# Normalised windowed attention with residual plus a top-two mixture of experts

A Trainium2 kernel in raw Bass, and a series of changes to it. Each change is traced through the code, then its result is given.

The kernel first loads 64 tiles of 128 tokens, normalises them into `xn`, transposes them into `xnT` and collects the gate logits in PSUM bank 4; `route` then picks two experts per token and computes a slot position for each pair. `attention` is a software pipeline over tiles: `qkv`, `qkt`, `load`, `scores`, `shift`, `scoresT`, `pv` and the `out_` steps of different tiles are queued in one iteration, with Q and K split into three bfloat16 parts that pass through the DRAM tensors `Dst`. It runs over blocks 0 to 11 while gpsimd scatters `xn` rows to `Xs`, then `experts` processes 71 slots of 256 rows, and the remaining blocks run while `combine` gathers the expert rows and stores the output. Every instruction goes into a per-engine list in `Queues`; a mark is a semaphore name with a count, and the only order between engines is a wait on such a mark. PSUM banks are handed on through the `bank` lists, and buffer slots through dictionaries of marks looked up with `get`.

## The inputs

The reference program's inputs, by name, type and shape:

~~~text
L0_attn_x: float32 [32, 256, 128]
L0_attn_Wqkv: float32 [384, 128]
L0_attn_Wproj: float32 [128, 128]
L0_attn_bproj: float32 [128]
L0_ffn_gate_w: float32 [8, 128]
L0_ffn_gate_b: float32 [8]
L0_ffn_w1: float32 [8, 128, 512]
L0_ffn_b1: float32 [8, 512]
L0_ffn_w2: float32 [8, 512, 128]
L0_ffn_b2: float32 [8, 128]
~~~

## The kernel

This version passes the check below.

~~~python
import concourse.bass as bass
from concourse import mybir
from contextlib import ExitStack
ENGINES = ("tensor", "vector", "scalar", "gpsimd", "sync")
class Queues:
    def __init__(self, sems):
        self.sems = sems
        self.count = {name: 0 for name in sems}
        self.lists = {e: [] for e in ENGINES}
        self.waited = {e: {} for e in ENGINES}
    def wait(self, eng, *marks):
        for mark in marks:
            if mark is None:
                continue
            name, value = mark
            if self.waited[eng].get(name, 0) < value:
                self.waited[eng][name] = value
                self.lists[eng].append(("wait", name, value))
    def put(self, eng, fn, *marks, inc=True):
        self.wait(eng, *marks)
        if not inc:
            self.lists[eng].append(("run", fn, None, 0))
            return None
        self.count[eng] += 1
        self.lists[eng].append(("run", fn, eng, 1))
        return (eng, self.count[eng])
    def dma(self, eng, sem, fn, *marks):
        self.wait(eng, *marks)
        self.count[sem] += 16
        self.lists[eng].append(("run", fn, sem, 16))
        return (sem, self.count[sem])
    def emit(self, name, eng):
        for what, *rest in self.lists[name]:
            if what == "wait":
                eng.wait_ge(self.sems[rest[0]], rest[1])
            else:
                fn, sem, n = rest
                ins = fn(eng)
                if sem is not None:
                    ins.then_inc(self.sems[sem], n)
def attention_moe_kernel(nc, x, wqkv, wproj, bproj, gate_w, gate_b, w1, b1, w2, b2, cf, cb, out):
    f32 = mybir.dt.float32
    bf16 = mybir.dt.bfloat16
    i32 = mybir.dt.int32
    ALU = mybir.AluOpType
    ACT = mybir.ActivationFunctionType
    AX = mybir.AxisListType
    P = 128
    NT = 64
    NB = 32
    NE = 8
    SL = 256
    NS = 64 + 7
    F = 512
    NEG = -3.0e38
    EPS = 1e-5
    SCALE = 8.0 ** -0.5
    NV = 6
    GRP = 8
    Dst = [nc.dram_tensor(f"stack_{i}", (2, 6, P, 256), bf16).ap() for i in range(3)]
    Xs = nc.dram_tensor("slots_x", (NS * SL, P), f32).ap()
    Ys = nc.dram_tensor("slots_y", (NS * SL, P), f32).ap()
    ctx = ExitStack()
    with ctx:
        def sb(name, shape, dt=f32):
            return ctx.enter_context(nc.sbuf_tensor(name, shape, dt))
        xr = sb("xr", [P, NT, P])
        xn = sb("xn", [P, NT, P])
        xnT = sb("xnT", [P, NT * P])
        wq_s = sb("wq_s", [P, 384])
        wp_s = sb("wp_s", [P, P])
        gw_s = sb("gw_s", [P, NE])
        bp_s = sb("bp_s", [P, P])
        gb_s = sb("gb_s", [P, NE])
        cf_s = sb("cf_s", [P, 128 + 1024 + 8 + NS])
        cb_s = sb("cb_s", [P, 7 * 128], bf16)
        identf = cf_s[:, 0:128]
        cosT = cf_s[:, 128:640].rearrange("p (t c) -> p t c", t=2)
        sinT = cf_s[:, 640:1152].rearrange("p (t c) -> p t c", t=2)
        iota8 = cf_s[:, 1152:1160]
        starts = cf_s[:, 1160:1160 + NS]
        identb = cb_s[:, 0:128]
        maskS = [cb_s[:, 128:256], cb_s[:, 256:384]]
        maskT = [cb_s[:, 384:512], cb_s[:, 512:640]]
        upper = cb_s[:, 640:768]
        onesb = cb_s[:, 768:896]
        bst = sb("bst", [P, 2, 6])
        mv = sb("mv", [P, NT, 2])
        nw = sb("nw", [P, 3, GRP])
        rs = sb("rs", [P, NT])
        ra = sb("ra", [P, 2, 256])
        rb = sb("rb", [P, 2, 256])
        rc = sb("rc", [P, 2, 256])
        sp = sb("sp", [P, 2, 2, 3, 256], bf16)
        r1 = sb("r1", [P, 2, 512])
        Qs = sb("Qs", [P, 3, 8 * 256], bf16)
        Ks = sb("Ks", [P, 3, 8 * 256], bf16)
        V = sb("V", [P, NV, 3, 16, 9])
        mx = sb("mx", [P, 2, 16])
        mr = sb("mr", [P, 2, 16])
        ms = sb("ms", [P, 2, 48], bf16)
        mT = sb("mT", [48, 2, P], bf16)
        PT = sb("PT", [P, 2, 1024])
        Os = sb("Os", [P, 2, 512])
        rd = sb("rd", [P, 2, 16])
        ys = sb("ys", [P, 2, P])
        yT = sb("yT", [P, 2, P])
        w1b = sb("w1b", [P, 2, F])
        w2b = sb("w2b", [P, 2, F])
        b1b = sb("b1b", [P, 2, 4])
        b2b = sb("b2b", [P, 2, P])
        xs = sb("xs", [P, 3, 2, P])
        xsT = sb("xsT", [P, 2, SL])
        hb = sb("hb", [P, 2, 4, SL])
        yb = sb("yb", [P, 2, 2, P])
        G = sb("G", [P, NT * NE])
        t1, t2 = w1b[:, 0, :], w1b[:, 1, :]
        tot, inc_ = w2b[:, 0, :], w2b[:, 1, :]
        zer = hb[:, 0, :, :].rearrange("p a b -> p (a b)")
        oh1 = hb[:, 1, 0:2, :].rearrange("p a b -> p (a b)")
        oh2 = hb[:, 1, 2:4, :].rearrange("p a b -> p (a b)")
        Mb = sb("Mb", [P, NT * NE], bf16)
        m1 = sb("m1", [P, NT])
        m2 = sb("m2", [P, NT])
        ix = sb("ix", [P, NT])
        pe_ = sb("pe_", [P, NT])
        pw = sb("pw", [P, 2, NT])
        pof = sb("pof", [P, 2, NT])
        pos = sb("pos", [P, 2, NT], i32)
        c8 = sb("c8", [P, 6, NE])
        ones8 = sb("ones8", [P, NT])
        te = sb("te", [P, 2, NS])
        tei = sb("tei", [P, NS], i32)
        g1 = sb("g1", [P, 2, 2, P])
        o1 = sb("o1", [P, 2, P])
        o2 = sb("o2", [P, 2, P])
        ps = ctx.enter_context(nc.psum_tensor("ps", [P, 8, 512], f32))
        names = list(ENGINES[:4]) + ["d_c", "d_xr"] + [f"d_x{g}" for g in range(NT // GRP)] \
            + ["d_z", "d_sc0", "d_sc1"] \
            + [f"d_w{i}" for i in range(3)] + [f"d_r{i}" for i in range(3)] + [f"d_m{i}" for i in range(2)] \
            + [f"d_e{i}" for i in range(3)] + [f"d_ew{i}" for i in range(2)] + [f"d_ey{i}" for i in range(2)] \
            + [f"d_g{i}" for i in range(2)] + [f"d_o{i}" for i in range(2)]
        sems = {n: ctx.enter_context(nc.semaphore("s_" + n)) for n in names}
        Q = Queues(sems)
        block = ctx.enter_context(nc.Block())
        bank = {b: [] for b in range(8)}
        def mm(o, l, r, start=True, stop=True, marks=(), inc=False):
            return Q.put("tensor", lambda e: e.matmul(o, l, r, start=start, stop=stop, skip_group_check=True),
                         *marks, inc=inc)
        def tr(o, i, ident, marks=(), inc=False):
            return Q.put("tensor", lambda e: e.transpose(o, i, ident), *marks, inc=inc)
        def act(o, i, f, marks=(), **kw):
            return Q.put("scalar", lambda e: e.activation(o, i, f, **kw), *marks)
        def tt(eng, o, a, b, op, *marks):
            return Q.put(eng, lambda e: e.tensor_tensor(o, a, b, op), *marks)
        def ts(eng, o, a, s1, s2, op0, op1, *marks):
            return Q.put(eng, lambda e: e.tensor_scalar(o, a, s1, s2, op0, op1), *marks)
        def ts1(eng, o, a, s1, op0, *marks):
            return Q.put(eng, lambda e: e.tensor_scalar(o, a, s1, None, op0), *marks)
        def stt(eng, o, a, s, b, op0, op1, *marks):
            return Q.put(eng, lambda e: e.scalar_tensor_tensor(out=o, in0=a, scalar=s, in1=b, op0=op0, op1=op1),
                         *marks)
        def cp(eng, o, i, *marks):
            return Q.put(eng, lambda e: e.tensor_copy(o, i), *marks)
        d_c = None
        for o, i in ((cf_s[:], cf), (cb_s[:], cb), (wq_s[:], wqkv), (wp_s[:], wproj), (gw_s[:], gate_w),
                     (bp_s[:], bproj.partition_broadcast(P)), (gb_s[:], gate_b.partition_broadcast(P))):
            d_c = Q.dma("scalar", "d_c", lambda e, o=o, i=i: e.dma_start(o, i))
        xv = x.rearrange("(t p) c -> p t c", p=P)
        d_x = [Q.dma("sync", f"d_x{g}", lambda e, g=g: e.dma_start(xr[:, g * GRP:(g + 1) * GRP, :],
                                                                xv[:, g * GRP:(g + 1) * GRP, :]))
               for g in range(NT // GRP)]
        k0 = Q.put("vector", lambda e: e.memset(zer[:], 0.0))
        vset = Q.put("gpsimd", lambda e: e.memset(V[:].rearrange("p a b h d -> p (a b h) d")[:, :, 8:9], 1.0))
        bank[4] = [Q.put("vector", lambda e: e.memset(ps[:, 4, :], 0.0))]
        k1 = Q.put("gpsimd", lambda e: e.memset(Ks[32:64, :, :], 1.0), vset)
        kset = Q.put("gpsimd", lambda e: e.memset(Ks[96:128, :, :], 1.0), k1)
        oset = Q.put("gpsimd", lambda e: e.memset(ones8[:], 1.0), kset)
        d_z = None
        NZ = NS * SL // 1024
        zv = Xs[0:NZ * 1024, :].rearrange("(n p j) c -> n p (j c)", p=P, j=8)
        for n in range(NZ):
            d_z = Q.dma("sync", "d_z", lambda e, n=n: e.dma_start(zv[n], zer[:]), k0)
        rem = NS * SL - NZ * 1024
        if rem:
            d_z = Q.dma("sync", "d_z", lambda e: e.dma_start(
                Xs[NZ * 1024:NS * SL, :].rearrange("(p j) c -> p (j c)", p=P), zer[:, 0:rem]), k0)
        xn_done, xr_done, xT_done = {}, {}, {}
        gate_done = None
        stat = {}
        for g in range(NT // GRP):
            us = range(g * GRP, (g + 1) * GRP)
            agg = None
            for u in us:
                a = Q.put("vector", lambda e, u=u: e.bn_stats(bst[:, u % 2, :], xr[:, u, :]),
                          d_x[g], stat.get(u - 2))
                agg = stat[u] = Q.put("vector", lambda e, u=u: e.bn_aggr(mv[:, u, :], bst[:, u % 2, :]), a)
            u0 = g * GRP
            var = mv[:, u0:u0 + GRP, 1]
            y, a_, b_ = nw[:, 0, :], nw[:, 1, :], rs[:, u0:u0 + GRP]
            k = ts1("vector", a_, var, EPS, ALU.add, agg)
            k = ts1("vector", y.bitcast(i32), a_.bitcast(i32), 1, ALU.logical_shift_right, k)
            k = ts("vector", b_.bitcast(i32), y.bitcast(i32), -1.0, float(0x5f3759df), ALU.mult, ALU.add, k)
            for it in range(4):
                k = tt("vector", y, b_, b_, ALU.mult, k)
                k = tt("vector", y, y, a_, ALU.mult, k)
                k = ts("vector", y, y, -0.5, 1.5, ALU.mult, ALU.add, k)
                k = tt("vector", b_, b_, y, ALU.mult, k)
            for u in us:
                eng = "vector" if u % 2 else "gpsimd"
                xn_done[u] = ts(eng, xn[:, u, :], xr[:, u, :], mv[:, u, 0:1], rs[:, u:u + 1],
                                ALU.subtract, ALU.mult, k)
            for u in us:
                xr_done[u] = tt("gpsimd", xr[:, u, :], xr[:, u, :], bp_s[:], ALU.add, xn_done[u], d_c)
            for q in range(GRP // 4):
                b = (g * (GRP // 4) + q) % 4
                for j in range(4):
                    u = u0 + 4 * q + j
                    k = tr(ps[:, b, j * P:(j + 1) * P], xn[:, u, :], identf, [xn_done[u], d_c, *bank[b]], inc=(j == 3))
                uu = u0 + 4 * q
                e = act(xnT[:, uu * P:(uu + 4) * P], ps[:, b, :], ACT.Copy, [k])
                bank[b] = [e]
                for j in range(4):
                    u = uu + j
                    xT_done[u] = e
                    gate_done = mm(ps[:, 4, u * NE:(u + 1) * NE], xnT[:, u * P:(u + 1) * P], gw_s[:],
                                   marks=[e, *bank[4]], inc=True)
        def b64(ap):
            return ap.unsqueeze(1).broadcast_to((P, NT, NE))
        def b8(ap):
            return ap.unsqueeze(2).broadcast_to((P, NT, NE))
        def v3(t):
            return t[:].rearrange("p (t e) -> p t e", e=NE)
        def route():
            nonlocal_bank = []
            k = Q.put("vector", lambda e: e.tensor_tensor(v3(G), ps[:, 4, :].rearrange("p (t e) -> p t e", e=NE),
                                                          b64(gb_s[:]), ALU.add), gate_done, d_c)
            bank[4] = [k]
            io = ts1("vector", c8[:, 5, :], iota8, -8.0, ALU.add)
            def pick(src, mtop, oh, k):
                k = Q.put("vector", lambda e: e.reduce_max(mtop[:], v3(src), AX.X), k)
                mk = k
                k = tt("vector", v3(t1), v3(src), b8(mtop[:]), ALU.is_equal, k)
                k = stt("vector", v3(t1), v3(t1), -8.0, b64(iota8), ALU.mult, ALU.add, k)
                k = Q.put("vector", lambda e: e.tensor_reduce(ix[:], v3(t1), AX.X, ALU.min), k)
                k = tt("vector", v3(oh), b64(c8[:, 5, :]), b8(ix[:]), ALU.is_equal, k, io)
                return k, mk
            k, _ = pick(G, m1, oh1, k)
            k = stt("vector", v3(t2), v3(oh1), NEG, v3(G), ALU.mult, ALU.add, k)
            k, mk = pick(t2, m2, oh2, k)
            kw = tt("vector", pe_[:], m2[:], m1[:], ALU.subtract, mk)
            kx = act(pe_[:], pe_[:], ACT.Exp, [kw])
            kM = tt("vector", Mb[:], oh1[:], oh2[:], ALU.add, k)
            kr = mm(ps[:, 5, :], upper, Mb[:], marks=[kM, *bank[5]], inc=True)
            kt = mm(ps[:, 6, :], onesb, Mb[:], marks=[*bank[6]], inc=True)
            k1_ = ts1("vector", m1[:], pe_[:], 1.0, ALU.add, kx, kw)
            k1_ = Q.put("vector", lambda e: e.reciprocal(pw[:, 0, :], m1[:]), k1_)
            kp = tt("vector", pw[:, 1, :], pe_[:], pw[:, 0, :], ALU.mult, k1_)
            k = cp("vector", tot[:], ps[:, 6, :], kt)
            bank[6] = [k]
            for ex in range(NE):
                ke = Q.put("vector", lambda e, ex=ex: e.tensor_tensor_scan(
                    v3(inc_)[:, :, ex], ones8[:], v3(tot)[:, :, ex], 0.0, ALU.mult, ALU.add), k, oset)
            k = ts1("vector", c8[:, 0, :], v3(inc_)[:, NT - 1, :], float(SL - 1), ALU.add, ke)
            k = cp("vector", c8[:, 1, :].bitcast(i32), c8[:, 0, :], k)
            k = ts1("vector", c8[:, 2, :].bitcast(i32), c8[:, 1, :].bitcast(i32), 8, ALU.logical_shift_right, k)
            k = ts1("vector", c8[:, 3, :], c8[:, 2, :].bitcast(i32), float(SL), ALU.mult, k)
            k = Q.put("vector", lambda e: e.tensor_tensor_scan(c8[:, 4, :], ones8[:, 0:NE], c8[:, 3, :], 0.0,
                                                              ALU.mult, ALU.add), k)
            kend = k
            k = tt("vector", c8[:, 0, :], c8[:, 4, :], c8[:, 3, :], ALU.subtract, k)
            k = tt("vector", t1[:], inc_[:], tot[:], ALU.subtract, k)
            k = tt("vector", t1[:], t1[:], ps[:, 5, :], ALU.add, k, kr)
            bank[5] = [k]
            k = tt("vector", v3(t1), v3(t1), b64(c8[:, 0, :]), ALU.add, k)
            kpos = k
            for n, oh in enumerate((oh1, oh2)):
                k = tt("vector", t2[:], t1[:], oh[:], ALU.mult, kpos, k)
                k = Q.put("vector", lambda e, n=n: e.reduce_sum(pof[:, n, :], v3(t2), AX.X), k)
            kpos = cp("vector", pos[:], pof[:], k)
            k = ts1("vector", te[:, 0, :], starts, c8[:, 4, 0:1], ALU.is_ge, kend)
            for ex in range(1, NE - 1):
                k = stt("vector", te[:, ex % 2, :], starts, c8[:, 4, ex:ex + 1], te[:, (ex - 1) % 2, :],
                        ALU.is_ge, ALU.add, k)
            kte = cp("vector", tei[:], te[:, (NE - 2) % 2, :], k)
            return kpos, kp, kte
        kpos, kp, kte = route()
        nsc = [0, 0]
        def scatter(u, n):
            i = (2 * u + n) % 2
            nsc[i] += 1
            return Q.dma("gpsimd", f"d_sc{i}", lambda e: e.indirect_dma_start(
                out=Xs, out_offset=bass.IndirectOffsetOnAxis(ap=pos[:, n, u:u + 1], axis=0),
                in_=xn[:, u, :], in_offset=None), kpos, d_z, xn_done[u])
        rope_done, qk_done, split_done, stw, stk, vdone = {}, {}, {}, {}, {}, {}
        mT_done, mload, exp_done, pv_done, st_done, red_done, os_done = {}, {}, {}, {}, {}, {}, {}
        msp, mx_done, att_done, s_done, trq = {}, {}, {}, {}, {}
        rbd, r1d, mrd, rcp, ysd, yTd, ph = {}, {}, {}, {}, {}, {}, {}
        def qkv(u):
            b, t = divmod(u, 2)
            c0 = u * P
            k = mm(ps[:, 5, 0:384], xnT[:, c0:c0 + P], wq_s[:], marks=[xT_done[u], d_c, *bank[5]], inc=(t == 0))
            if t == 1:
                k = mm(ps[:, 5, 384:512], xnT[:, c0 - 64:c0 + 64], wq_s[:, 256:384], inc=True)
            s = u % 2
            qk = ps[:, 5, 0:256].rearrange("p (a i r h) -> p a i r h", a=2, i=4, r=2)
            a = tt("vector", ra[:, s, :], ps[:, 5, 0:256], cosT[:, t, :], ALU.mult, k, rope_done.get(u - 2))
            bo = rb[:, s, :].rearrange("p (a r h) -> p a r h", a=8, r=2)
            so = sinT[:, t, :].rearrange("p (a r h) -> p a r h", a=8, r=2)
            qs = ps[:, 5, 0:256].rearrange("p (a r h) -> p a r h", a=8, r=2)
            b0 = tt("vector", bo[:, :, 0, :], qs[:, :, 1, :], so[:, :, 0, :], ALU.mult)
            b1_ = tt("vector", bo[:, :, 1, :], qs[:, :, 0, :], so[:, :, 1, :], ALU.mult)
            vb = b % NV
            if t == 0:
                v = act(V[:, vb, 0, :, 0:8], ps[:, 5, 256:384].rearrange("p (h d) -> p h d", d=8), ACT.Copy,
                        [k, vset, pv_done.get((2 * (b - NV) + 1, 1)), b1_])
            else:
                v = act(V[:, vb, 1:3, :, 0:8], ps[:, 5, 256:512].rearrange("p (a h d) -> p a h d", a=2, d=8),
                        ACT.Copy, [k, vset, b1_])
            vdone[u] = v
            bank[5] = [b1_, v]
            rope_done[u] = tt("gpsimd", rc[:, s, :], ra[:, s, :], rb[:, s, :], ALU.add, b1_, trq.get(u - 2))
            rbd[u] = b1_
        def qkt(b):
            for t in range(2):
                u = 2 * b + t
                for a in range(2):
                    k = tr(ps[:, 6, a * 256 + t * P:a * 256 + (t + 1) * P], rc[:, u % 2, a * P:(a + 1) * P], identf,
                           [rope_done[u], *bank[6]], inc=(a == 1))
                trq[u] = k
            s = b % 2
            hi = act(sp[:, s, :, 0, :], ps[:, 6, :].rearrange("p (a t) -> p a t", a=2), ACT.Copy,
                     [k, stw.get(b - 2)])
            r = tt("vector", r1[:, s, :].rearrange("p (a t) -> p a t", a=2),
                   ps[:, 6, :].rearrange("p (a t) -> p a t", a=2), sp[:, s, :, 0, :], ALU.subtract, hi,
                   split_done.get(b - 2))
            bank[6] = [r]
            rv = r1[:, s, :].rearrange("p (a t) -> p a t", a=2)
            mid = cp("gpsimd", sp[:, s, :, 1, :], rv, r, stw.get(b - 2))
            lo = tt("gpsimd", sp[:, s, :, 2, :], rv, sp[:, s, :, 1, :], ALU.subtract, mid)
            split_done[b] = lo
            D = Dst[b % 3]
            Dv = D.rearrange("a s c t -> a c s t")
            for a, (d0, n, s0) in ((0, (0, 3, 0)), (0, (3, 2, 0)), (0, (5, 1, 0))):
                stw[b] = Q.dma("sync", f"d_w{b % 3}", lambda e, d0=d0, n=n: e.dma_start(
                    Dv[0, :, d0:d0 + n, :], sp[:, s, 0, 0:n, :]), lo, stk.get(b - 3))
            for d0, n, s0 in ((0, 3, 0), (3, 2, 1), (5, 1, 2)):
                stw[b] = Q.dma("sync", f"d_w{b % 3}", lambda e, d0=d0, n=n, s0=s0: e.dma_start(
                    Dv[1, :, d0:d0 + n, :], sp[:, s, 1, s0:s0 + 1, :].broadcast_to((P, n, 256))))
        def load(b):
            s = b % 3
            D = Dst[b % 3]
            for a, T in ((0, Qs), (1, Ks)):
                Dv = D[a].rearrange("s (d h) t -> (s d) (h t)", h=16)
                for g in range(2):
                    stk[b] = Q.dma("sync", f"d_r{s}", lambda e, g=g, T=T, Dv=Dv: e.dma_start(
                        T[64 * g:64 * g + 48, s, :], Dv[:, g * 2048:(g + 1) * 2048]),
                        stw[b], kset, st_done.get((2 * (b - 3) + 1, 1)))
        def scores(u, g):
            b, t = divmod(u, 2)
            s = b % 3
            p0 = 64 * g
            for c in range(2):
                o = ps[:, c, :].rearrange("p (h k) -> p h k", h=4)
                mm(o, identb, maskS[t].unsqueeze(1).broadcast_to((P, 4, P)), True, False,
                   [*bank[c], d_c, stk[b]])
            for c in range(2):
                for h4 in range(4):
                    hh = 4 * c + h4
                    for blk in range(2):
                        j = 2 * t + blk
                        w0 = max(0, 64 * (j - 1))
                        k = mm(ps[64 * blk:64 * blk + 64, c, h4 * P:(h4 + 1) * P],
                               Qs[p0:p0 + 48, s, hh * 256 + 64 * j:hh * 256 + 64 * j + 64],
                               Ks[p0:p0 + 48, s, hh * 256 + w0:hh * 256 + w0 + P], False, True,
                               inc=(hh == 7 and blk == 1))
            m = Q.put("vector", lambda e: e.tensor_reduce(
                mx[:, u % 2, 8 * g:8 * g + 8], ps[:, 0:2, :].rearrange("p c (h k) -> p (c h) k", k=P), AX.X,
                ALU.max, negate=True), k, mrd.get(u - 2))
            bank[0] = bank[1] = [m]
            if g == 1:
                s2 = u % 2
                mv3 = ms[:, s2, :]
                h_ = cp("gpsimd", mv3[:, 0:16], mx[:, s2, :], m, mT_done.get(u - 2))
                r = tt("gpsimd", mr[:, s2, :], mx[:, s2, :], mv3[:, 0:16], ALU.subtract, h_, msp.get(u - 2))
                mrd[u] = r
                m_ = cp("gpsimd", mv3[:, 16:32], mr[:, s2, :], r)
                msp[u] = tt("gpsimd", mv3[:, 32:48], mr[:, s2, :], mv3[:, 16:32], ALU.subtract, m_)
        def shift(u):
            b, t = divmod(u, 2)
            s2 = u % 2
            pb = ps[0:48, 7, 0:64].bitcast(bf16)
            k = tr(pb, ms[:, s2, :], identb, [msp[u], *bank[7], d_c], inc=True)
            mT_done[u] = k
            c = act(mT[:, s2, :], pb, ACT.Copy, [k, mload.get(u - 2)])
            bank[7] = [c]
            for g in range(2):
                for part in range(3):
                    mload[u] = Q.dma("sync", f"d_m{s2}", lambda e, g=g, part=part: e.dma_start(
                        Qs[64 * g + 48 + part:64 * g + 49 + part, b % 3, :].rearrange(
                            "p (h t) -> p h t", h=8)[:, :, t * P:(t + 1) * P],
                        mT[16 * part + 8 * g:16 * part + 8 * g + 8, s2, :]),
                        c, st_done.get((2 * (b - 3) + 1, 1)))
        def scoresT(u, g):
            b, t = divmod(u, 2)
            s = b % 3
            p0 = 64 * g
            for c in range(2):
                o = ps[:, 2 + c, :].rearrange("p (h q) -> p h q", h=4)
                mm(o, identb, maskT[t].unsqueeze(1).broadcast_to((P, 4, P)), True, False,
                   [*bank[2 + c], mload[u], stk[b]])
            for c in range(2):
                for h4 in range(4):
                    hh = 4 * c + h4
                    wins = [(0, 0, P)] if t == 0 else [(64, 128, 64), (128, 192, 64)]
                    for w, q0, n in wins:
                        k = mm(ps[:, 2 + c, h4 * P + q0 - t * P:h4 * P + q0 - t * P + n],
                               Ks[p0:p0 + 51, s, hh * 256 + w:hh * 256 + w + P],
                               Qs[p0:p0 + 51, s, hh * 256 + q0:hh * 256 + q0 + n], False, True,
                               inc=(hh == 7 and (w, q0, n) == wins[-1]))
            st_done[(u, g)] = k
            i = (2 * u + g) % 2
            e = act(PT[:, i, :], ps[:, 2:4, :].rearrange("p c k -> p (c k)"), ACT.Exp,
                    [k, pv_done.get((u - 1, g))], scale=SCALE)
            bank[2] = bank[3] = [e]
            exp_done[(u, g)] = e
        def pv(u, g):
            b, t = divmod(u, 2)
            i = (2 * u + g) % 2
            vb = b % NV
            for hh in range(8):
                h = 8 * g + hh
                s_, j_ = divmod(h, 4)
                wins = [(0, 0, P)] if t == 0 else [(2, 0, 64), (1, 64, 64)]
                for w, q0, n in wins:
                    k = mm(ps[32 * j_:32 * j_ + 9, 4, s_ * P + q0:s_ * P + q0 + n],
                           V[:, vb, w, h, :], PT[:, i, hh * P + q0:hh * P + q0 + n],
                           marks=[exp_done[(u, g)], vdone[2 * b + t], *(bank[4] if g == 0 else [])],
                           inc=(hh == 7 and (w, q0, n) == wins[-1]))
            pv_done[(u, g)] = k
            if g == 1:
                os_done[u] = act(Os[:, u % 2, :], ps[:, 4, :], ACT.Copy, [k, rcp.get(u - 2)])
                bank[4] = [os_done[u]]
        def out_a(u):
            s = u % 2
            for j in range(4):
                k = tr(ps[:, 6, j * P:(j + 1) * P], Os[:, s, j * P:(j + 1) * P], identf, [os_done[u], *bank[6]],
                       inc=(j == 3))
            rcp[u] = k
            ov = ps[:, 6, :].rearrange("p (h d) -> p h d", d=32)
            r = Q.put("vector", lambda e: e.reciprocal(rd[:, s, :], ov[:, :, 8]), k, ysd.get(u - 2))
            ysd[u] = y = tt("vector", ys[:, s, :].rearrange("p (h d) -> p h d", d=8), ov[:, :, 0:8],
                            rd[:, s, :].unsqueeze(2).broadcast_to((P, 16, 8)), ALU.mult, r, yTd.get(u - 2))
            bank[6] = [y]
        def out_b(u):
            s = u % 2
            k = tr(ps[:, 7, 0:P], ys[:, s, :], identf, [ysd[u], *bank[7]], inc=True)
            yTd[u] = k
            c = act(yT[:, s, :], ps[:, 7, 0:P], ACT.Copy, [k, ph.get(u - 2)])
            bank[7] = [c]
        def out_c(u):
            s = u % 2
            c = bank[7]
            k = mm(ps[:, 7, 128:256], yT[:, s, :], wp_s[:], marks=[*c], inc=True)
            ph[u] = k
            att_done[u] = tt("vector", xr[:, u, :], ps[:, 7, 128:256], xr[:, u, :], ALU.add, k, xr_done[u])
            bank[7] = [att_done[u]]
        xsT_done, xs_ld, w_ld, gel, y_done, h_done, s1_done, s2_done, xt_pe = {}, {}, {}, {}, {}, {}, {}, {}, {}
        y_st = {}
        bankH = {"last": None}
        def eload(i, first):
            def loads(e):
                return e.dma_start(xs[:, i % 3, :, :], Xs[i * SL:(i + 1) * SL, :].rearrange("(s p) c -> p s c", p=P))
            xs_ld[i] = Q.dma("sync", f"d_e{i % 3}", loads, *first, xt_pe.get(i - 3))
        def wload(i):
            s = i % 2
            vals = {}
            def la(e):
                vals["e"] = e.value_load(tei[0:1, i:i + 1], min_val=0, max_val=NE - 1)
                return e.dma_start(w1b[:, s, :], w1[bass.ds(vals["e"], 1), :, :].rearrange("a p f -> p (a f)"))
            def lb(e):
                return e.dma_start(w2b[:, s, :], w2[bass.ds(vals["e"], 1), :, :].rearrange("a (p c) d -> p (a c d)", c=4))
            def lc(e):
                return e.dma_start(b1b[:, s, :], b1[bass.ds(vals["e"], 1), :].rearrange("a (p c) -> p (a c)", c=4))
            def ld(e):
                return e.dma_start(b2b[:, s, :], b2[bass.ds(vals["e"], 1), :].broadcast_to((P, P)))
            Q.dma("sync", f"d_ew{s}", la, kte, s1_done.get(i - 2))
            Q.dma("sync", f"d_ew{s}", lb, s2_done.get(i - 2))
            Q.dma("sync", f"d_ew{s}", lc, gel.get((i - 2, 3)))
            w_ld[i] = Q.dma("sync", f"d_ew{s}", ld, y_done.get(i - 2))
        def etr(i):
            s = i % 2
            bk = 6 + s
            for j in range(2):
                k = tr(ps[:, bk, j * P:(j + 1) * P], xs[:, i % 3, j, :], identf, [xs_ld[i], *bank[bk]], inc=(j == 1))
            xt_pe[i] = k
            xsT_done[i] = cp("vector", xsT[:, s, :], ps[:, bk, 0:SL], k, s1_done.get(i - 2))
            bank[bk] = [xsT_done[i]]
        def up(i):
            s = i % 2
            wv = w1b[:, s, :].rearrange("p (f c) -> p f c", c=4)
            for c in range(4):
                bk = 2 * s + c // 2
                o = ps[:, bk, (c % 2) * SL:(c % 2 + 1) * SL]
                k = mm(o, wv[:, :, c], xsT[:, s, :], marks=[w_ld[i], xsT_done[i], *(bank[bk] if c % 2 == 0 else [])],
                       inc=True)
                if c % 2 == 1:
                    for cc in (c - 1, c):
                        oo = ps[:, bk, (cc % 2) * SL:(cc % 2 + 1) * SL]
                        gel[(i, cc)] = act(hb[:, s, cc, :], oo, ACT.Gelu, [k, s2_done.get(i - 2)],
                                           bias=b1b[:, s, cc:cc + 1])
                    bank[bk] = [gel[(i, c)]]
            s1_done[i] = k
        def down(i):
            s = i % 2
            bk = 4 + s
            for j in range(2):
                for c in range(4):
                    k = mm(ps[:, bk, j * P:(j + 1) * P], hb[:, s, c, j * P:(j + 1) * P], w2b[:, s, c * P:(c + 1) * P],
                           c == 0, c == 3, marks=[gel[(i, 3)], *(bank[bk] if j == 0 and c == 0 else [])],
                           inc=(j == 1 and c == 3))
            s2_done[i] = k
            y_done[i] = tt("vector", yb[:, s, :, :], ps[:, bk, 0:SL].rearrange("p (j d) -> p j d", j=2),
                           b2b[:, s, :].unsqueeze(1).broadcast_to((P, 2, P)), ALU.add, k, y_st.get(i - 2))
            bank[bk] = [y_done[i]]
            y_st[i] = Q.dma("sync", f"d_ey{s}", lambda e: e.dma_start(
                Ys[i * SL:(i + 1) * SL, :].rearrange("(s p) c -> p s c", p=P), yb[:, s, :, :]), y_done[i])
        def experts(first):
            for i in range(min(2, NS)):
                eload(i, first)
                wload(i)
            etr(0)
            up(0)
            for i in range(NS):
                if i + 2 < NS:
                    eload(i + 2, first)
                if i + 1 < NS:
                    etr(i + 1)
                    up(i + 1)
                down(i)
                if i + 2 < NS:
                    wload(i + 2)
        comb, o_st, gat, o1d = {}, {}, {}, {}
        def combine(u):
            s = u % 2
            for n in range(2):
                gat[u] = Q.dma("gpsimd", f"d_g{s}", lambda e, n=n: e.indirect_dma_start(
                    out=g1[:, s, n, :], out_offset=None, in_=Ys,
                    in_offset=bass.IndirectOffsetOnAxis(ap=pos[:, n, u:u + 1], axis=0)),
                    y_st[NS - 1], y_st[NS - 2], comb.get(u - 2))
            k = stt("vector", o1[:, s, :], g1[:, s, 0, :], pw[:, 0, u:u + 1], xr[:, u, :], ALU.mult, ALU.add,
                    gat[u], att_done[u], kp, comb.get(u - 2))
            comb[u] = stt("vector", o2[:, s, :], g1[:, s, 1, :], pw[:, 1, u:u + 1], o1[:, s, :], ALU.mult, ALU.add,
                          k, o_st.get(u - 2))
            o_st[u] = Q.dma("sync", f"d_o{s}", lambda e: e.dma_start(out[u * P:(u + 1) * P, :], o2[:, s, :]), comb[u])
        def attention(b0, b1e, extra):
            u0, u1 = 2 * b0, 2 * b1e
            for n in range(u0 - 8, u1 + 2):
                def on(v):
                    return u0 <= v < u1
                if on(n + 2):
                    scores(n + 2, 0)
                if on(n):
                    scoresT(n, 0)
                if on(n - 1):
                    pv(n - 1, 1)
                if n % 2 == 0 and on(n + 6):
                    qkt((n + 6) // 2)
                if on(n + 8):
                    qkv(n + 8)
                if on(n + 2):
                    scores(n + 2, 1)
                if on(n - 1):
                    out_a(n - 1)
                if on(n):
                    scoresT(n, 1)
                    pv(n, 0)
                if on(n - 1):
                    out_b(n - 1)
                if on(n - 1):
                    out_c(n - 1)
                if on(n + 2):
                    shift(n + 2)
                if n % 2 == 0 and on(n + 4):
                    load((n + 4) // 2)
                extra(n)
        todo = [(u, n) for u in range(NT) for n in range(2)]
        last_sc = {}
        def do_scatter(n):
            for _ in range(4):
                if todo:
                    u, k = todo.pop(0)
                    last_sc[k] = scatter(u, k)
        SPLIT = 12
        attention(0, SPLIT, do_scatter)
        while todo:
            do_scatter(0)
        experts([last_sc[0], last_sc[1]])
        ready = list(range(NT))
        def do_combine(n):
            for _ in range(2):
                if ready and ready[0] in att_done and ready[0] < n - 1:
                    combine(ready.pop(0))
        attention(SPLIT, NB, do_combine)
        while ready:
            combine(ready.pop(0))
        Q.wait("sync", o_st[NT - 1], o_st[NT - 2])
        @block.sync
        def _(e):
            Q.emit("sync", e)
        @block.tensor
        def _(e):
            Q.emit("tensor", e)
        @block.vector
        def _(e):
            Q.emit("vector", e)
        @block.scalar
        def _(e):
            Q.emit("scalar", e)
        @block.gpsimd
        def _(e):
            Q.emit("gpsimd", e)
def _constants():
    import numpy as np
    import ml_dtypes
    half = 4
    inv = (1.0 / np.float32(10000.0) ** (np.arange(half, dtype=np.float32) / np.float32(half))).astype(np.float32)
    fr = (np.arange(256, dtype=np.float32)[:, None] * inv[None, :]).astype(np.float32)
    cos, sin = np.cos(fr).astype(np.float32), np.sin(fr).astype(np.float32)
    d = np.arange(8)
    sign = np.where(d % 2 == 0, -1.0, 1.0).astype(np.float32)
    C = np.repeat(cos[:, d // 2], 16, axis=1)
    S = np.repeat(sin[:, d // 2] * sign, 16, axis=1)
    C = np.concatenate([C, C], 1).reshape(2, 128, 256).transpose(1, 0, 2).reshape(128, 512)
    S = np.concatenate([S, S], 1).reshape(2, 128, 256).transpose(1, 0, 2).reshape(128, 512)
    one = np.ones((128, 1), np.float32)
    cf = np.concatenate([np.eye(128, dtype=np.float32), C, S, one * np.arange(8, dtype=np.float32),
                         one * (256.0 * np.arange(71, dtype=np.float32))], 1)
    bad = -3.0e38
    def allowed(q, k):
        return (k <= q) & (q - k <= 64)
    r = np.arange(128)
    mS, mT = [], []
    for t in range(2):
        q = (128 * t + r)[:, None]
        w0 = np.maximum(0, 64 * (2 * t + r // 64 - 1))[:, None]
        mS.append(np.where(allowed(q, w0 + r[None, :]), 0.0, bad))
        w = np.where(t == 0, 0, 64 * (2 * t + r // 64 - 1))[None, :]
        mT.append(np.where(allowed((128 * t + r)[None, :], w + r[:, None]), 0.0, bad))
    up = (r[:, None] < r[None, :]).astype(np.float32)
    cb = np.concatenate([np.eye(128), *mS, *mT, up, np.ones((128, 128))], 1).astype(ml_dtypes.bfloat16)
    return np.ascontiguousarray(cf.astype(np.float32)), np.ascontiguousarray(cb)
def kernel(**inputs):
    import numpy as _np
    import concourse.bacc as _bacc
    from concourse import mybir as _mybir
    from concourse.bass_utils import run_bass_kernel_spmd as _run
    g = {k: _np.asarray(v) for k, v in inputs.items()}
    wq = g["L0_attn_Wqkv"].reshape(3, 16, 8, 128)
    wq = _np.concatenate([wq[0].transpose(1, 0, 2).reshape(128, 128), wq[1].transpose(1, 0, 2).reshape(128, 128),
                          wq[2].reshape(128, 128)], 0).T
    cf, cb = _constants()
    arrays = {
        "x": g["L0_attn_x"].reshape(8192, 128), "wqkv": wq, "wproj": g["L0_attn_Wproj"].T,
        "bproj": g["L0_attn_bproj"], "gate_w": g["L0_ffn_gate_w"].T, "gate_b": g["L0_ffn_gate_b"],
        "w1": g["L0_ffn_w1"], "b1": g["L0_ffn_b1"], "w2": g["L0_ffn_w2"], "b2": g["L0_ffn_b2"], "cf": cf, "cb": cb}
    arrays = {"in_" + k: _np.ascontiguousarray(v) for k, v in arrays.items()}
    nc = _bacc.Bacc("TRN2", target_bir_lowering=False, num_devices=1)
    args = [nc.dram_tensor(k, a.shape, _mybir.dt.from_np(a.dtype), kind="ExternalInput").ap()
            for k, a in arrays.items()]
    o = nc.dram_tensor("out_0", (8192, 128), _mybir.dt.float32, kind="ExternalOutput").ap()
    attention_moe_kernel(nc, *args, o)
    r = _run(nc, [arrays], core_ids=[0])
    return r.results[0]["out_0"].reshape(32, 256, 128)
~~~

## The check

Each version is built for the chip and then run in the instruction-level simulator with its race detector on. The run must end, and the outputs must be finite and agree with the reference within bounds. A version can fail by a data race (a PSUM bank conflict among them), a semaphore race, a deadlock, NaN or inf, wrong values, a read of memory that it has not written, or a refusal by the build. The simulator fills memory that was never written with NaN and refuses most reads of bytes that still belong to an earlier tile.

## Change 1, to the kernel above

~~~diff
--- before.py
+++ after.py
@@ -88,6 +88,7 @@
         mv = sb("mv", [P, NT, 2])
         nw = sb("nw", [P, 3, GRP])
         rs = sb("rs", [P, NT])
+        zer = sb("zer", [P, 1024])
         ra = sb("ra", [P, 2, 256])
         rb = sb("rb", [P, 2, 256])
         rc = sb("rc", [P, 2, 256])
@@ -95,7 +96,7 @@
         r1 = sb("r1", [P, 2, 512])
         Qs = sb("Qs", [P, 3, 8 * 256], bf16)
         Ks = sb("Ks", [P, 3, 8 * 256], bf16)
-        V = sb("V", [P, NV, 3, 16, 9])
+        V = sb("V", [P, 4, 3, 16, 32])
         mx = sb("mx", [P, 2, 16])
         mr = sb("mr", [P, 2, 16])
         ms = sb("ms", [P, 2, 48], bf16)
~~~

The change allocates a separate `zer` buffer of 1024 floats per partition and reshapes `V` from `[P, NV, 3, 16, 9]` to `[P, 4, 3, 16, 32]`. Two things are to be checked: whether every slot `vb` that `qkv` and `pv` take of `V` lies inside its second dimension, and whether all the `sb` buffers together still fit in a partition of SBUF.

`NV = 6`, so `vb = b % NV` in `qkv` and `pv` runs over 0 to 5, while the new second dimension of `V` admits 0 to 3. Block 4 takes slot 4 and block 5 takes slot 5, both outside `V`. This is a fault, but `qkv` and `pv` are called only after every `sb` call has returned, so the question of space is met first.

The Trainium skill's page on SBUF gives 224 KiB per partition, of which 16 KiB are DMA-descriptor scratch, so about 208 KiB remain. In the kernel before the diff the buffers ahead of `hb` take 189676 bytes, 98304 of them for `xr`, `xn` and `xnT`. The new `zer` adds 4096. `V` grows from 6 * 3 * 16 * 9 * 4 = 10368 to 4 * 3 * 16 * 32 * 4 = 24576 bytes, which adds 14208.

That makes 207980 bytes before `hb = sb("hb", [P, 2, 4, SL])`, which needs 8192. The sum of 216172 exceeds the about 212,800 bytes that this leaves, so `hb` cannot be placed.

Verdict: the build refuses it.

Result: the version was refused by the build.

~~~text
AssertionError: ran out of SBUF while allocating tensor hb (dt.float32[128, 2, 4, 256]); need 8192B, have 4832B (base=224512, top=229344)
  line 673, in kernel: attention_moe_kernel(nc, *args, o)
  line 115, in attention_moe_kernel: hb = sb("hb", [P, 2, 4, SL])
  line 66, in sb: return ctx.enter_context(nc.sbuf_tensor(name, shape, dt))
~~~

## Change 2, to the kernel above

~~~diff
--- before.py
+++ after.py
@@ -163,13 +163,15 @@
         def cp(eng, o, i, *marks):
             return Q.put(eng, lambda e: e.tensor_copy(o, i), *marks)
         d_c = None
-        for o, i in ((cf_s[:], cf), (cb_s[:], cb), (wq_s[:], wqkv), (wp_s[:], wproj), (gw_s[:], gate_w),
+        cb_f = hb[:, 1, :, :].rearrange("p a b -> p (a b)")[:, 0:896]
+        for o, i in ((cf_s[:], cf), (cb_f, cb), (wq_s[:], wqkv), (wp_s[:], wproj), (gw_s[:], gate_w),
                      (bp_s[:], bproj.partition_broadcast(P)), (gb_s[:], gate_b.partition_broadcast(P))):
             d_c = Q.dma("scalar", "d_c", lambda e, o=o, i=i: e.dma_start(o, i))
         xv = x.rearrange("(t p) c -> p t c", p=P)
         d_x = [Q.dma("sync", f"d_x{g}", lambda e, g=g: e.dma_start(xr[:, g * GRP:(g + 1) * GRP, :],
                                                                 xv[:, g * GRP:(g + 1) * GRP, :]))
                for g in range(NT // GRP)]
+        d_b = Q.put("scalar", lambda e: e.activation(cb_s[:], cb_f, ACT.Copy), d_c)
         k0 = Q.put("vector", lambda e: e.memset(zer[:], 0.0))
         vset = Q.put("gpsimd", lambda e: e.memset(V[:].rearrange("p a b h d -> p (a b h) d")[:, :, 8:9], 1.0))
         bank[4] = [Q.put("vector", lambda e: e.memset(ps[:, 4, :], 0.0))]
@@ -243,7 +245,7 @@
                 k = tt("vector", v3(t1), v3(src), b8(mtop[:]), ALU.is_equal, k)
                 k = stt("vector", v3(t1), v3(t1), -8.0, b64(iota8), ALU.mult, ALU.add, k)
                 k = Q.put("vector", lambda e: e.tensor_reduce(ix[:], v3(t1), AX.X, ALU.min), k)
-                k = tt("vector", v3(oh), b64(c8[:, 5, :]), b8(ix[:]), ALU.is_equal, k, io)
+                k = tt("vector", v3(oh), b64(c8[:, 5, :]), b8(ix[:]), ALU.is_equal, k, io, d_b)
                 return k, mk
             k, _ = pick(G, m1, oh1, k)
             k = stt("vector", v3(t2), v3(oh1), NEG, v3(G), ALU.mult, ALU.add, k)
@@ -251,7 +253,7 @@
             kw = tt("vector", pe_[:], m2[:], m1[:], ALU.subtract, mk)
             kx = act(pe_[:], pe_[:], ACT.Exp, [kw])
             kM = tt("vector", Mb[:], oh1[:], oh2[:], ALU.add, k)
-            kr = mm(ps[:, 5, :], upper, Mb[:], marks=[kM, *bank[5]], inc=True)
+            kr = mm(ps[:, 5, :], upper, Mb[:], marks=[kM, d_b, *bank[5]], inc=True)
             kt = mm(ps[:, 6, :], onesb, Mb[:], marks=[*bank[6]], inc=True)
             k1_ = ts1("vector", m1[:], pe_[:], 1.0, ALU.add, kx, kw)
             k1_ = Q.put("vector", lambda e: e.reciprocal(pw[:, 0, :], m1[:]), k1_)
@@ -390,7 +392,7 @@
             b, t = divmod(u, 2)
             s2 = u % 2
             pb = ps[0:48, 7, 0:64].bitcast(bf16)
-            k = tr(pb, ms[:, s2, :], identb, [msp[u], *bank[7], d_c], inc=True)
+            k = tr(pb, ms[:, s2, :], identb, [msp[u], *bank[7], d_b], inc=True)
             mT_done[u] = k
             c = act(mT[:, s2, :], pb, ACT.Copy, [k, mload.get(u - 2)])
             bank[7] = [c]
@@ -622,7 +624,6 @@
             Q.emit("gpsimd", e)
 def _constants():
     import numpy as np
-    import ml_dtypes
     half = 4
     inv = (1.0 / np.float32(10000.0) ** (np.arange(half, dtype=np.float32) / np.float32(half))).astype(np.float32)
     fr = (np.arange(256, dtype=np.float32)[:, None] * inv[None, :]).astype(np.float32)
@@ -648,7 +649,7 @@
         w = np.where(t == 0, 0, 64 * (2 * t + r // 64 - 1))[None, :]
         mT.append(np.where(allowed((128 * t + r)[None, :], w + r[:, None]), 0.0, bad))
     up = (r[:, None] < r[None, :]).astype(np.float32)
-    cb = np.concatenate([np.eye(128), *mS, *mT, up, np.ones((128, 128))], 1).astype(ml_dtypes.bfloat16)
+    cb = np.concatenate([np.eye(128), *mS, *mT, up, np.ones((128, 128))], 1).astype(np.float32)
     return np.ascontiguousarray(cf.astype(np.float32)), np.ascontiguousarray(cb)
 def kernel(**inputs):
     import numpy as _np
~~~

The change passes `cb` as float32, loads it into `cb_f`, a view of `hb[:, 1]`, and casts it into `cb_s` on the scalar engine under the mark `d_b`. Two things are to be checked: whether every tensor-engine read of `cb_s`, including those in `scores` and `scoresT`, follows the cast, and whether the writes of `oh1` and `oh2` follow its read of `cb_f`.

`d_b` is the first `Q.put` on the scalar queue, so its mark is count 1 of the scalar semaphore. It waits for `d_c` at 112, the sum of seven loads at 16 each, so `cb_f` has landed. The gate matmuls on the tensor queue wait for `e`, a scalar instruction of count 2 or more; ScalarE is strict FIFO, so that count includes the cast. `route` adds `d_b` for `upper`, and `onesb` follows it. `scores`, `scoresT` and `shift` are queued after `route`, behind these waits, so `identb` and the masks are read after the cast although `scores` names `d_c` and not `d_b`.

`cb_f` covers 896 of the 1024 floats of `hb[:, 1]`; `oh1` is the first 512 of them and `oh2` the last 512. `pick` writes `oh1` on vector with `d_b` among its marks, and the write of `oh2` stands later on the same queue, behind the same wait. The memset `k0` touches only `hb[:, 0]`. The load is float32 to float32, so the DMA does not cast.

Verdict: it passes the check.

Result: the version passed the check.

## Change 3, to the kernel above

~~~diff
--- before.py
+++ after.py
@@ -163,7 +163,8 @@
         def cp(eng, o, i, *marks):
             return Q.put(eng, lambda e: e.tensor_copy(o, i), *marks)
         d_c = None
-        for o, i in ((cf_s[:], cf), (cb_s[:], cb), (wq_s[:], wqkv), (wp_s[:], wproj), (gw_s[:], gate_w),
+        cb_f = hb[:, 1, :, :].rearrange("p a b -> p (a b)")[:, 0:896]
+        for o, i in ((cf_s[:], cf), (cb_f, cb), (wq_s[:], wqkv), (wp_s[:], wproj), (gw_s[:], gate_w),
                      (bp_s[:], bproj.partition_broadcast(P)), (gb_s[:], gate_b.partition_broadcast(P))):
             d_c = Q.dma("scalar", "d_c", lambda e, o=o, i=i: e.dma_start(o, i))
         xv = x.rearrange("(t p) c -> p t c", p=P)
~~~

The change defines `cb_f` as a float32 view of `hb[:, 1]` and makes it, in place of `cb_s`, the destination of the load of `cb`. Two things are to be checked: whether `cb_s` is written before `identb`, the masks, `upper` and `onesb` are read from it, and whether the scalar queue may issue a DMA from bfloat16 `cb` to float32 `cb_f`.

The entry `(cb_s[:], cb)` in the load list was the write of `cb_s`; the entry is now `(cb_f, cb)`, so the constants go to `hb[:, 1]`. `identb`, `maskS`, `maskT`, `upper` and `onesb` are still slices of `cb_s`. The matmul with `upper` in `route` would therefore read memory that was never written. That fault needs the kernel to run.

`_constants` ends `cb` with `.astype(ml_dtypes.bfloat16)`, and `kernel` declares each input with `_mybir.dt.from_np(a.dtype)`, so the source is bfloat16. `hb` takes the default `dt=f32` of `sb`, and `rearrange` keeps that type, so the destination is float32. The transfer has to turn 2-byte elements into 4-byte elements, which is a cast.

The list is issued by `Q.dma("scalar", "d_c", ...)`. The Trainium skill's page on DMA says that a cast during DMA is for GpSimd's software path only, and that this is enforced at build time. `Q.emit("scalar", e)` calls `e.dma_start(o, i)` during the build, so the refusal comes before any read of `cb_s`.

Verdict: the build refuses it.

Result: the version was refused by the build.

~~~text
ValueError: only gpsimd can initiate dmas that cast (dtypes that differ, or float32r to float32r), but attempted to cast in_=AP(tensor=DRamTensorHandle(name='in_cb', shape=VecI64([128, 896]), dtype=dt.bfloat16, base_partition=0, manual_sbuf_range=None, manual_base_name=None, donated_from=None), offset=0, ap=[[896, 128], [1, 896]], const_val=None, runtime_checks=(), dep_tracking_offset=None) to out=AP(tensor=SBTensorHandle(name='hb', shape=VecI64([128, 2, 4, 256]), dtype=dt.float32, base_partition=0, manual_sbuf_range=None, manual_base_name=None, donated_from=None), offset=1024, ap=[[2048, 128], [1, 896]], const_val=None, runtime_checks=(), dep_tracking_offset=None)
  line 618, in attention_moe_kernel: @block.scalar
  line 620, in _: Q.emit("scalar", e)
  line 38, in emit: ins = fn(eng)
[cut]
~~~

## Change 4, to the kernel above

~~~diff
--- before.py
+++ after.py
@@ -577,17 +577,19 @@
                     pv(n, 0)
                 if on(n - 1):
                     out_b(n - 1)
+                if n % 2 == 0 and on(n + 6):
+                    qkt((n + 6) // 2)
                 if on(n - 1):
                     out_c(n - 1)
                 if on(n + 2):
                     shift(n + 2)
-                if n % 2 == 0 and on(n + 4):
+                if n % 2 == 1 and on(n + 4):
                     load((n + 4) // 2)
                 extra(n)
         todo = [(u, n) for u in range(NT) for n in range(2)]
         last_sc = {}
         def do_scatter(n):
-            for _ in range(4):
+            for _ in range(6):
                 if todo:
                     u, k = todo.pop(0)
                     last_sc[k] = scatter(u, k)
~~~

The change adds a `qkt` call after `out_b` in `attention`, moves `load` from even to odd `n`, and raises the scatters per `do_scatter` from four to six. Two things are to be checked: whether at each `qkt` call `rc` holds the two tiles of that block, and whether `load` of a block is queued before the first `scores` that reads its `Qs` and `Ks`.

For even `n` the block is `(n + 6) // 2`, with tiles `n + 6` and `n + 7` in `rc` slots 0 and 1. The first `qkt` stands ahead of `qkv(n + 8)`, so both tiles are there. The added one stands behind it, and the add of `qkv(n + 8)` writes slot 0 over tile `n + 6`, so nothing keeps the block in `rc` for it.

`load` of block `b` now falls at `n = 2b - 3`, and `scores(2b, 0)` at `n = 2b - 2`, so the load is queued first and this place holds.

The second call also rewrites `r1[:, s, :]`. At `n = -6`, block 0, vector's first `r` fills slot 0 and gpsimd's `mid` and `lo` read it. The second `r` waits for its `hi` and `split_done.get(b - 2)`, which is None. That `hi` waits for transposes behind `rope_done` and `bank[6] = [r]`; the gpsimd adds so covered precede `mid`. Vector may overwrite `r1` while `mid` reads it. The add that overwrites `rc` stands behind `mid` and `lo` on the gpsimd queue, so `r1` can conflict before it runs.

Verdict: it fails with a data race.

Result: the version failed with a data race.

~~~text
RaceCondition: Single-core race (core 0)
WRITE(r1) without proper synchronization with prior op READ(r1) which is Pool instruction #120, but this WRITE is only synchronized with Pool instructions through #113.
Prior Instruction I-16086 :  PL TensorCopy wait:S[s_vector]>=370 out=[dt.bfloat16@sp_set+256:[[3072, 128], [768, 2], [1, 256]]] in=[dt.float32@r1_set:[[1024, 128], [1, 512]]]  update:S[s_gpsimd]++1
Current Instruction I-12593 : DVE TensorTensor wait:S[s_scalar]>=22 out=[dt.float32@r1_set:[[1024, 128], [1, 512]]] in=[dt.float32@ps_set+3072:[[4096, 128], [1, 512]], dt.bfloat16@sp_set:[[3072, 128], [768, 2], [1, 256]]] op=AluOpType.subtract  update:S[s_vector]++1
~~~

## Change 5, to the kernel above

~~~diff
--- before.py
+++ after.py
@@ -173,9 +173,9 @@
         k0 = Q.put("vector", lambda e: e.memset(zer[:], 0.0))
         vset = Q.put("gpsimd", lambda e: e.memset(V[:].rearrange("p a b h d -> p (a b h) d")[:, :, 8:9], 1.0))
         bank[4] = [Q.put("vector", lambda e: e.memset(ps[:, 4, :], 0.0))]
-        k1 = Q.put("gpsimd", lambda e: e.memset(Ks[32:64, :, :], 1.0), vset)
-        kset = Q.put("gpsimd", lambda e: e.memset(Ks[96:128, :, :], 1.0), k1)
-        oset = Q.put("gpsimd", lambda e: e.memset(ones8[:], 1.0), kset)
+        k1 = Q.put("gpsimd", lambda e: e.memset(Ks[32:64, :, :], 1.0))
+        kset = Q.put("gpsimd", lambda e: e.memset(Ks[96:128, :, :], 1.0))
+        oset = Q.put("gpsimd", lambda e: e.memset(ones8[:], 1.0))
         d_z = None
         NZ = NS * SL // 1024
         zv = Xs[0:NZ * 1024, :].rearrange("(n p j) c -> n p (j c)", p=P, j=8)
@@ -374,15 +374,15 @@
                                Qs[p0:p0 + 48, s, hh * 256 + 64 * j:hh * 256 + 64 * j + 64],
                                Ks[p0:p0 + 48, s, hh * 256 + w0:hh * 256 + w0 + P], False, True,
                                inc=(hh == 7 and blk == 1))
-            m = Q.put("vector", lambda e: e.tensor_reduce(
-                mx[:, u % 2, 8 * g:8 * g + 8], ps[:, 0:2, :].rearrange("p c (h k) -> p (c h) k", k=P), AX.X,
-                ALU.max, negate=True), k, mrd.get(u - 2))
+            m = Q.put("vector", lambda e: e.reduce_max(
+                mx[:, u % 2, 8 * g:8 * g + 8], ps[:, 0:2, :].rearrange("p c (h k) -> p (c h) k", k=P), AX.X),
+                k, mrd.get(u - 2))
             bank[0] = bank[1] = [m]
             if g == 1:
                 s2 = u % 2
                 mv3 = ms[:, s2, :]
-                h_ = cp("gpsimd", mv3[:, 0:16], mx[:, s2, :], m, mT_done.get(u - 2))
-                r = tt("gpsimd", mr[:, s2, :], mx[:, s2, :], mv3[:, 0:16], ALU.subtract, h_, msp.get(u - 2))
+                h_ = ts1("gpsimd", mv3[:, 0:16], mx[:, s2, :], -1.0, ALU.mult, m, mT_done.get(u - 2))
+                r = stt("gpsimd", mr[:, s2, :], mx[:, s2, :], -1.0, mv3[:, 0:16], ALU.mult, ALU.subtract, h_)
                 mrd[u] = r
                 m_ = cp("gpsimd", mv3[:, 16:32], mr[:, s2, :], r)
                 msp[u] = tt("gpsimd", mv3[:, 32:48], mr[:, s2, :], mv3[:, 16:32], ALU.subtract, m_)
~~~

The change drops the marks between the opening gpsimd memsets, and moves the negation of the row maximum from the vector reduction to gpsimd instructions, without the `msp.get(u - 2)` mark. Two things are to be checked: whether `mr` is rewritten only after `msp[u - 2]` has read it, and whether gpsimd accepts `scalar_tensor_tensor` and leaves the negated maximum's residual in `mr`.

`mr[:, s2, :]` is written by `r` and read by `m_` and by the instruction of `msp[u]`, all on gpsimd. `r` still carries `h_`, which is queued after `msp[u - 2]`. Each `put` adds one to the gpsimd semaphore, and while `r` waits nothing behind it has issued, so reaching the count of `h_` takes every earlier increment, that of `msp[u - 2]` included. The first place holds without the dropped mark.

`stt` builds `e.scalar_tensor_tensor` on the engine it is given, and here that is "gpsimd". The arithmetic is right: `mx` times -1.0 minus the rounded part is the residual. The instruction, however, belongs to the Vector engine alone; `route` and `combine` pass "vector" to `stt`. `Q.emit("gpsimd", e)` makes the call while the program is built, so the build refuses it.

The unmarked memsets are a second fault: those of `V` and `Ks[32:64, :, :]` let different Q7 cores write the same partitions with no order between them. Only a run meets that, so the refusal comes first.

Verdict: the build refuses it.

Result: the version was refused by the build.

~~~text
ValueError: I-15657: Engine Pool is invalid for TensorScalarPtr instruction. Must be DVE. A scalar_tensor_tensor runs only on the Vector engine (DVE), and the compiler refuses the program. Use nc.vector.scalar_tensor_tensor
  line 620, in attention_moe_kernel: @block.gpsimd
  line 622, in _: Q.emit("gpsimd", e)
  line 38, in emit: ins = fn(eng)
  line 161, in <lambda>: return Q.put(eng, lambda e: e.scalar_tensor_tensor(out=o, in0=a, scalar=s, in1=b, op0=op0, op1=op1),
~~~

## Change 6, to the kernel above

~~~diff
--- before.py
+++ after.py
@@ -648,7 +648,7 @@
         w = np.where(t == 0, 0, 64 * (2 * t + r // 64 - 1))[None, :]
         mT.append(np.where(allowed((128 * t + r)[None, :], w + r[:, None]), 0.0, bad))
     up = (r[:, None] < r[None, :]).astype(np.float32)
-    cb = np.concatenate([np.eye(128), *mS, *mT, up, np.ones((128, 128))], 1).astype(ml_dtypes.bfloat16)
+    cb = np.concatenate([np.eye(128), *mS, *mT, up, np.ones((128, 128))], 1).astype(np.float32)
     return np.ascontiguousarray(cf.astype(np.float32)), np.ascontiguousarray(cb)
 def kernel(**inputs):
     import numpy as _np
~~~

The change makes `_constants` return `cb` as float32 instead of bfloat16, with the buffers and loads in the kernel left as they were. Two things are to be checked: whether the scalar queue may issue the DMA from `cb` to `cb_s` with these two dtypes, and whether `cb_s` then holds the bfloat16 identity, masks, `upper` and `onesb` that the matmuls read.

`kernel` declares each input with `_mybir.dt.from_np(a.dtype)`, so the float32 array makes `cb` a float32 DRAM tensor. The destination is `sb("cb_s", [P, 7 * 128], bf16)`. Both sides have 128 by 896 elements, but of 4 bytes on one side and 2 on the other. The pair `(cb_s[:], cb)` is the second entry of the list that `Q.dma("scalar", "d_c", ...)` issues.

A DMA of the scalar queue uses hardware-generated descriptors, which copy or transpose; a conversion of dtype is open only to DMAs issued from gpsimd, and this is enforced at build time. `Q.emit("scalar", e)` calls `e.dma_start(o, i)` during the build, and the second load is refused there.

The second place would be sound in itself. `cb_s` keeps its bfloat16 type and its column ranges, 0 and 1 are exact in bfloat16, and -3.0e38 rounds to a finite value. That load is the write of `cb_s`, though, and it is not accepted, so the first place decides.

Verdict: the build refuses it.

Result: the version was refused by the build.

~~~text
ValueError: only gpsimd can initiate dmas that cast (dtypes that differ, or float32r to float32r), but attempted to cast in_=AP(tensor=DRamTensorHandle(name='in_cb', shape=VecI64([128, 896]), dtype=dt.float32, base_partition=0, manual_sbuf_range=None, manual_base_name=None, donated_from=None), offset=0, ap=[[896, 128], [1, 896]], const_val=None, runtime_checks=(), dep_tracking_offset=None) to out=AP(tensor=SBTensorHandle(name='cb_s', shape=VecI64([128, 896]), dtype=dt.bfloat16, base_partition=0, manual_sbuf_range=None, manual_base_name=None, donated_from=None), offset=0, ap=[[896, 128], [1, 896]], const_val=None, runtime_checks=(), dep_tracking_offset=None)
  line 617, in attention_moe_kernel: @block.scalar
  line 619, in _: Q.emit("scalar", e)
  line 38, in emit: ins = fn(eng)
[cut]
~~~

## Change 7, to the kernel above

~~~diff
--- before.py
+++ after.py
@@ -427,13 +427,13 @@
         def pv(u, g):
             b, t = divmod(u, 2)
             i = (2 * u + g) % 2
-            vb = b % NV
+            vb = b % 4
             for hh in range(8):
                 h = 8 * g + hh
                 s_, j_ = divmod(h, 4)
                 wins = [(0, 0, P)] if t == 0 else [(2, 0, 64), (1, 64, 64)]
                 for w, q0, n in wins:
-                    k = mm(ps[32 * j_:32 * j_ + 9, 4, s_ * P + q0:s_ * P + q0 + n],
+                    k = mm(ps[32 * j_:32 * j_ + 32, 4, s_ * P + q0:s_ * P + q0 + n],
                            V[:, vb, w, h, :], PT[:, i, hh * P + q0:hh * P + q0 + n],
                            marks=[exp_done[(u, g)], vdone[2 * b + t], *(bank[4] if g == 0 else [])],
                            inc=(hh == 7 and (w, q0, n) == wins[-1]))
~~~

The change makes `pv` take its slot of `V` as `b % 4` instead of `b % NV`, and widens each matmul output from 9 to 32 partitions. Two things are to be checked: whether `pv` reads the slot of `V` that `qkv` wrote for the same block, and whether the output's partition count equals the number of columns in `V[:, vb, w, h, :]`.

`qkv` writes slot `b % NV` with `NV = 6`, and `pv` now reads slot `b % 4`. For blocks 0 to 3 the two agree. Block 4 is written to slot 4 and read from slot 0, where `qkv` has by then put block 6, so its output would mix in the wrong values. That is a fault of values, visible only when the kernel runs.

`V` is allocated as `[P, NV, 3, 16, 9]`, so `V[:, vb, w, h, :]` is 128 partitions by 9 columns: eight values and the ones column that `vset` fills. A matmul computes `lhsT.T @ rhs`, so its output has one partition per column of the stationary operand, which is 9 here. The new output slice `ps[32 * j_:32 * j_ + 32, 4, ...]` has 32 partitions. The free sizes do agree, `n` columns in `PT` and `n` in `ps`.

The mismatch is already there in `pv(0, 0)` at `hh = 0`, where both slot formulas give 0. `Q.emit("tensor", e)` forms this matmul during the build, which refuses it before block 4's slot can matter.

Verdict: the build refuses it.

Result: the version was refused by the build.

~~~text
AssertionError: matmul output partition dimension mismatch: expected 9 (lhsT free dimension), but got 32
  line 611, in attention_moe_kernel: @block.tensor
  line 613, in _: Q.emit("tensor", e)
  line 38, in emit: ins = fn(eng)
  line 148, in <lambda>: return Q.put("tensor", lambda e: e.matmul(o, l, r, start=start, stop=stop, skip_group_check=True),
~~~

## Change 8, to the kernel above

~~~diff
--- before.py
+++ after.py
@@ -310,10 +310,10 @@
             qs = ps[:, 5, 0:256].rearrange("p (a r h) -> p a r h", a=8, r=2)
             b0 = tt("vector", bo[:, :, 0, :], qs[:, :, 1, :], so[:, :, 0, :], ALU.mult)
             b1_ = tt("vector", bo[:, :, 1, :], qs[:, :, 0, :], so[:, :, 1, :], ALU.mult)
-            vb = b % NV
+            vb = b % 4
             if t == 0:
                 v = act(V[:, vb, 0, :, 0:8], ps[:, 5, 256:384].rearrange("p (h d) -> p h d", d=8), ACT.Copy,
-                        [k, vset, pv_done.get((2 * (b - NV) + 1, 1)), b1_])
+                        [k, vset, pv_done.get((2 * (b - 4) + 1, 1)), b1_])
             else:
                 v = act(V[:, vb, 1:3, :, 0:8], ps[:, 5, 256:512].rearrange("p (a h d) -> p a h d", a=2, d=8),
                         ACT.Copy, [k, vset, b1_])
~~~

The change makes `qkv` choose its slot of `V` as `b % 4` and wait on the `pv_done` entry of block `b - 4`, in place of `NV` in both. Two things are to be checked: whether `pv` reads the slot that `qkv` wrote for that block, and whether the `pv_done` entry is already recorded when `qkv` looks it up.

`qkv` now writes slot `b % 4`, while `pv` still reads `vb = b % NV` with `NV = 6`. Blocks 0 to 3 agree. Block 4 is written to slot 0 and read from slot 4, whose value columns would hold nothing written. That is a fault, but `pv` reaches block 4 only at `n = 8`.

`attention` calls `qkv(u)` at `n = u - 8`. For `u = 2b` the key `(2 * (b - 4) + 1, 1)` is tile `u - 7`, and `pv(u - 7, 1)` is called at `n = u - 6`, two iterations later. In the first `attention` call the `get` therefore returns None, and the copy into `V` waits for no earlier reader.

At `n = 0`, `qkv(8)` queues the copy of block 4 into slot 0, window 0. Only later in that iteration is `pv(0, 0)` queued, which reads the same slot and window for block 0. The scalar order is the `Exp` of `(0, 0)`, the `hi` of block 3, then this copy. `pv(0, 0)` waits for `exp_done[(0, 0)]` and `vdone[0]`, both ahead of the copy, so read and overwrite of `V` are unordered.

Verdict: it fails with a data race.

Result: the version failed with a data race.

~~~text
RaceCondition: Single-core race (core 0)
READ(V) without proper synchronization with prior op WRITE(V) which is Activation instruction #40, but this READ is only synchronized with Activation instructions through #38.
Prior Instruction I-14002 : ACT Activation wait:S[s_vector]>=399 out=[dt.float32@V_set:[[2592, 128], [9, 16], [1, 8]]] in=[dt.float32@ps_set+2816:[[4096, 128], [1, 128]], 0, 1, 0] func=ActivationFunctionType.Copy  update:S[s_scalar]++1
Current Instruction I-3632 :  PE Matmult out=[dt.float32@ps_set+2048:[[4096, 9], [1, 128]]] in=[dt.float32@PT_set:[[2048, 128], [1, 128]], dt.float32@V_set:[[2592, 128], [1, 9]]] start_tensor_calc=True stop_tensor_calc=True tile_size=(128, 32) tile_position=(0, 0) 
~~~
